# A change to a kernel

A Trainium2 kernel in raw Bass. Each change is traced through the code before it is run; then its result is given, and at the end why.

## The inputs

The reference program's inputs, by name, type and shape:

~~~text
x: float32 [2048, 128]
adj: int32 [2048, 2048]
L0_gnn_W: float32 [128, 128]
L0_gnn_b_W: float32 [128]
L0_gnn_a_vec: float32 [256]
L0_gnn_b_a: float32 [1]
L0_ffn_Wr: float32 [128, 64]
L0_ffn_br: float32 [64]
L0_ffn_W1: float32 [64, 128, 256]
L0_ffn_b1: float32 [64, 256]
L0_ffn_W2: float32 [64, 256, 128]
L0_ffn_b2: float32 [64, 128]
~~~

## The kernel

This version passes the check below. Parts that the changes do not touch are left out, as marked.

~~~python
from contextlib import ExitStack
import concourse.bass as bass
from concourse import mybir
def build(nc, x, adj, weights, biases, w1b, w2, b2, out):
    F32, BF16, I32, U32 = mybir.dt.float32, mybir.dt.bfloat16, mybir.dt.int32, mybir.dt.uint32
    ALU, ACT = mybir.AluOpType, mybir.ActivationFunctionType
    AX = mybir.AxisListType
    P = 128
    N, D = x.shape
    T = N // P
    E = b2.shape[0]
    HID = w2.shape[2] * P
    HB = HID // P
    TOPK = 2
    GRP = 4
    START = [0, 4, 8, 11, 14, T]
    NG = len(START) - 1
    SIZE = [START[q + 1] - START[q] for q in range(NG)]
    SLOT = [0, GRP, 0, 3, 6]
    COUNTED = 3
    CB = 4
    W1W = HID + HB
    ROW = D + 2
    ID_COL, GATE_COL = D, D + 1
    MAX_TILES = TOPK * N // P + E - 1
    U = 8
    UW = 4
    TILES = -(-MAX_TILES // U) * U
    assert TILES <= P and TILES % (2 * U) == 0
    EPS = 1e-5
    SLOPE = 0.2
    PENALTY = -(2.0 ** 53)
    SKIP = 1 << 20
    LOWEST = -3.0e38
    ctx = ExitStack()
    with ctx:
        def sb(name, shape, dt=F32):
            return ctx.enter_context(nc.sbuf_tensor(name, shape, dt))
        def sem(name):
            return ctx.enter_context(nc.semaphore(name))
        table = nc.dram_tensor("table", (E * N, ROW), F32, kind="Internal").ap()
        result = nc.dram_tensor("result", (TOPK * N, D), F32, kind="Internal").ap()
        arena = sb("arena", [P, 12 * N + 2 * T])
        def carver(at):
            def carve(width, *dims):
                view = arena[:, at[0]:at[0] + width]
                at[0] += width
                return view
            return carve
        carve = carver([0])
# ... lines 51 to 57 left out
        carve = carver([0])
        w1a = carve(E * W1W).rearrange("p (e w) -> p e w", e=E)
        rows_in = carve(U * ROW).rearrange("p (u w) -> p u w", u=U)
        xgT = carve(U * P).rearrange("p (u i) -> p u i", u=U)
        hT = carve(U * HB * P).rearrange("p (u b i) -> p u b i", u=U, b=HB)
        ys = carve(U * D).rearrange("p (u d) -> p u d", u=U)
        w1s = carve(UW * W1W).rearrange("p (u w) -> p u w", u=UW)
        t_rep = carve(3 * P).rearrange("p (k i) -> p k i", k=3)
        etab = carve(2 * P).bitcast(I32).rearrange("p (k i) -> p k i", k=2)
        skip = carve(P)
        crow, strow, tg, t_hot = (carve(E) for _ in range(4))
        t_junk = carve(2 * E).rearrange("p (k e) -> p k e", k=2)
        combT = arena[0:E, 2 * N:3 * N]
        zl = arena[:, 0:2 * N].rearrange("p (k t d) -> p k t d", k=TOPK, t=T)
# ... lines 72 to 74 left out
        w2s = sb("w2s", [P, E, HB, D])
        store_row = sb("store_row", [P, U], I32)
        rows_out = sb("rows_out", [P, T, TOPK, ROW])
        x2T = sb("x2T", [P, GRP * P])
        a2rep, bwrep, a2w = (x2T[:, k * P:(k + 1) * P] for k in range(3))
        ident = sb("ident", [P, P])
        before = sb("before", [P, P], BF16)
        upto = sb("upto", [P, P], BF16)
        ones = sb("ones", [P, P], BF16)
        iota_e = sb("iota_e", [P, E])
        iota_i = sb("iota_i", [P, E], I32)
        pidx_i = sb("pidx_i", [P, 1], I32)
        pidx = sb("pidx", [P, 1])
# ... lines 88 to 112 left out
        both = sb("both", [P, 2 * GRP, E], BF16)
# ... lines 114 to 125 left out
        comb = sb("comb", [P, T, E])
        fill = comb[:, :, :].rearrange("p t e -> p (t e)")[:, 0:ROW]
        ci = sb("ci", [E, 1], I32)
        ci2 = sb("ci2", [E, 1], I32)
        ntf = sb("ntf", [E, 1])
        ntrep = sb("ntrep", [E, P], BF16)
        t_e = sb("t_e", [P, 1])
        t_c = sb("t_c", [P, 1])
        t_s = sb("t_s", [P, 1])
        t_k = sb("t_k", [P, 1])
        t_last = sb("t_last", [P, 1])
        t_start = sb("t_start", [P, 1])
        t_ec = sb("t_ec", [P, 1])
        t_vals = sb("t_vals", [P, 3])
        bank = [ctx.enter_context(nc.psum_tensor(f"bank{i}", [P, 512], F32)) for i in range(8)]
        OB, M0, M1 = bank[4:6], bank[6], bank[7]
        d_x = [sem(f"d_x{i}") for i in range(4)]
        d_small = sem("d_small")
        d_w2 = sem("d_w2")
        d_adj = [sem(f"d_adj{i}") for i in range(4)]
        d_fill = sem("d_fill")
        d_put = sem("d_put")
        s_const = sem("s_const")
        s_pool = sem("s_pool")
        s_fill = sem("s_fill")
# ... lines 151 to 169 left out
        s_lk = sem("s_lk")
        s_pt = sem("s_pt")
        s_ea = sem("s_ea")
        s_o = sem("s_o")
# ... lines 174 to 198 left out
        s_tp = sem("s_tp")
        s_tt = sem("s_tt")
        s_tab = sem("s_tab")
        e_r = [sem(f"e_r{i}") for i in range(U)]
        e_put = [sem(f"e_put{i}") for i in range(U)]
        e_xt = sem("e_xt")
        e_xts = sem("e_xts")
        e_h = sem("e_h")
        e_ha = sem("e_ha")
        e_hb = sem("e_hb")
        e_y = sem("e_y")
        e_ys = sem("e_ys")
        e_id = sem("e_id")
# ... lines 212 to 215 left out
        d_w1 = sem("d_w1")
        s_nm2 = sem("s_nm2")
        e_wc = sem("e_wc")
        block = ctx.enter_context(nc.Block())
        def xp(u):
            return bank[u % 2][:, 0:P]
        def hp(u, b):
            return bank[2 + 2 * b + u % 2][:, 0:P]
        def yp(u):
            return bank[6 + u % 2][:, 0:D]
        def kept(q):
            return slice(SLOT[q], SLOT[q] + SIZE[q])
        def low(t):
            return low_r[:, t % 2, :]
        def numbers(engine, name):
            return [engine.alloc_register(f"{name}{u}") for u in range(U)]
        @block.sync
        def _(sp):
            xt = x.rearrange("(t p) d -> p t d", p=P)
            for c in range(4):
                sp.dma_start(xs[:, 4 * c:4 * c + 4, :], xt[:, 4 * c:4 * c + 4, :]).then_inc(d_x[c], 16)
            FILLS = 8
            padded = table.rearrange("(e n) w -> n e w", e=E)[0:P, :, :]
            for t in range(4, T):
                sp.wait_ge(s_lk, t - 3)
                if 4 <= t < 4 + FILLS:
                    e0, ne = (t - 4) * (E // FILLS), E // FILLS
                    if t == 4:
                        sp.wait_ge(s_fill, 3)
                    sp.dma_start(padded[:, e0:e0 + ne, :],
                                 fill.rearrange("p (e w) -> p e w", e=1).to_broadcast([P, ne, ROW])).then_inc(d_fill, 16)
                if t >= 12:
                    e0, ne = (t - 12) * (E // 4), E // 4
                    sp.dma_start(w2s[:, e0:e0 + ne, :, :], w2[:, e0:e0 + ne, :, :]).then_inc(d_w2, 16)
            CH = 8
            for c in range(E // CH):
                last = (c + 1) * CH * W1W
                if last <= 4 * N:
                    sp.wait_ge(s_lk, T)
                elif last <= 7 * N:
                    sp.wait_ge(s_pt, 4 * T)
                else:
                    sp.wait_ge(s_o, T)
                sp.dma_start(w1a[:, c * CH:(c + 1) * CH, :], w1b[:, c * CH:(c + 1) * CH, :]).then_inc(d_w1, 16)
            sp.wait_ge(s_tab, 3)
            first_row = numbers(sp, "first_row")
            sp.wait_ge(d_put, 16 * TOPK * T)
            sp.load(first_row, etab[0:1, 1, 0:U])
            for u in range(U):
                r = sp.snap(first_row[u], min_val=0, max_val=E * N - P)
                sp.dma_start(rows_in[:, u, :], table[bass.ds(r, P), :]).then_inc(e_r[u], 16)
            with sp.Fori(1, TILES // U) as i:
                sp.load(first_row, etab[0:1, 1, bass.ds(i * U, U)])
                for u in range(U):
                    r = sp.snap(first_row[u], min_val=0, max_val=E * N - P)
                    sp.wait_ge(e_ys, i * U + (u + 1 - U))
                    sp.wait_ge(e_id, i * U + (u + 1 - U))
                    sp.dma_start(rows_in[:, u, :], table[bass.ds(r, P), :]).then_inc(e_r[u], 16)
            for u in range(U):
                sp.wait_ge(e_put[u], 16 * (TILES // U))
            zt = result.rearrange("(k t p) d -> p k t d", k=TOPK, p=P)
            for c in range(4):
                for k in range(TOPK):
                    sp.dma_start(zl[:, k, 4 * c:4 * c + 4, :], zt[:, k, 4 * c:4 * c + 4, :]).then_inc(d_z[c], 16)
            ot = out.rearrange("(t p) d -> p t d", p=P)
            for c in range(4):
                sp.wait_ge(s_f2, c + 1)
                sp.dma_start(ot[:, 4 * c:4 * c + 4, :], xs[:, 4 * c:4 * c + 4, :]).then_inc(d_out, 16)
            sp.wait_ge(d_out, 64)
        @block.gpsimd
        def _(pool):
            def link(ins, n=[0]):
                n[0] += 1
                ins.then_inc(s_pl, 1)
                pool.wait_ge(s_pl, n[0])
            def load(t):
                if t >= 4:
                    pool.wait_ge(s_pen, t - 3)
                pool.dma_start(adj_r[:, t % 4, :], adj[t * P:(t + 1) * P, :]).then_inc(d_adj[t % 4], 16)
# ... lines 295 to 298 left out
            pool.memset(fill, 0.0).then_inc(s_fill, 1)
            pool.wait_ge(s_fill, 1)
            pool.memset(fill[:, ID_COL:ID_COL + 1].bitcast(I32), SKIP).then_inc(s_fill, 2)
# ... lines 302 to 307 left out
            pool.iota(iota_i[:, :], pattern=[[1, E]], base=0, channel_multiplier=0)
            pool.iota(ids[:, :, :], pattern=[[P, T], [N, TOPK]], base=0, channel_multiplier=1)
            link(pool.iota(pidx_i[:, :], pattern=[[1, 1]], base=0, channel_multiplier=1))
            pool.tensor_copy(iota_e[:, :], iota_i[:, :])
# ... lines 312 to 333 left out
            def place(q, t):
                pool.wait_ge(s_pos, q + 1)
                for k in range(TOPK):
                    pool.indirect_dma_start(table[:, :], bass.IndirectOffsetOnAxis(pos[:, t, k:k + 1], 0),
                                            rows_out[:, t, k, :], None).then_inc(d_put, 16)
            def combine(q):
                n = SIZE[q]
                if q >= 1:
                    pool.wait_ge(s_comb, q)
                for k in range(TOPK):
                    ins = pool.tensor_tensor(cm[:, k, 0:n, :], hot[:, k, kept(q), :],
                                             gate[:, k, kept(q)].rearrange("p (g e) -> p g e", e=1).to_broadcast([P, n, E]), ALU.mult)
                link(ins)
                pool.tensor_tensor(comb[:, START[q]:START[q + 1], :], cm[:, 0, 0:n, :], cm[:, 1, 0:n, :], ALU.add).then_inc(s_comb, 1)
            load(4)
            for s in range(T + 7):
# ... lines 350 to 353 left out
                if s == START[1] + 6:
                    pool.wait_ge(d_fill, 16 * 8)
# ... lines 356 to 364 left out
            for q in range(2, NG):
                combine(q)
            limit = pool.alloc_register("last_result_row")
            pool.reg_mov(limit, TOPK * N - 1)
            def store(u):
                pool.indirect_dma_start(result[:, :], bass.IndirectOffsetOnAxis(store_row[:, u:u + 1], 0),
                                        ys[:, u, :], None, bounds_check=limit, oob_is_err=False).then_inc(e_put[u], 16)
            rounds = 2
            for n in range(rounds * U):
                pool.wait_ge(e_ys, n + 1)
                pool.wait_ge(e_id, n + 1)
                store(n % U)
            tile = pool.alloc_register("tiles_stored")
            pool.reg_mov(tile, rounds * U + 1)
            with pool.Fori(1, TILES // (rounds * U)) as i:
                for n in range(rounds * U):
                    pool.wait_ge(e_ys, tile)
                    pool.wait_ge(e_id, tile)
                    pool.reg_add(tile, tile, 1)
                    store(n % U)
        @block.scalar
        def _(act):
# ... lines 387 to 438 left out
            def relu(u, n):
                act.wait_ge(e_h, n)
                act.activation(hT[:, u, 0, :], hp(u, 0), ACT.Relu, bias=w1s[:, u % UW, HID:HID + 1]).then_inc(e_ha, 1)
            def weigh(u, n, stored=None):
                act.wait_ge(e_y, n)
                if stored is not None:
                    act.wait_ge(e_put[u], stored)
                act.activation(ys[:, u, :], yp(u), ACT.Copy, scale=rows_in[:, u, GATE_COL:GATE_COL + 1]).then_inc(e_ys, 1)
            relu(0, 1)
            for u in range(U):
                relu((u + 1) % U, u + 2)
                weigh(u, u + 1)
            with act.Fori(1, TILES // U - 1) as i:
                for u in range(U):
                    relu((u + 1) % U, i * U + (u + 2))
                    weigh(u, i * U + (u + 1), i * 16)
            for u in range(U):
                if u < U - 1:
                    relu(u + 1, TILES - U + u + 2)
                weigh(u, TILES - U + u + 1, 16 * (TILES // U - 1))
# ... lines 459 to 462 left out
        def _(dve):
            chain = [0]
            def link(ins):
                chain[0] += 1
                ins.then_inc(s_dve, 1)
                dve.wait_ge(s_dve, chain[0])
# ... lines 469 to 605 left out
            dve.wait_ge(s_tp, 1)
            link(dve.tensor_scalar(ci[:, :], M0[0:E, 0:1], float(P - 1), None, ALU.add))
            dve.tensor_copy(crow[:, :], M0[:, E:2 * E])
            link(dve.tensor_scalar(ci2[:, :], ci[:, :], P.bit_length() - 1, None, ALU.arith_shift_right))
            link(dve.tensor_copy(ntf[:, :], ci2[:, :]))
            dve.tensor_copy(ntrep[:, :], ntf[:, :].to_broadcast([E, P])).then_inc(s_tt, 1)
            dve.wait_ge(s_tp, 2)
            link(dve.tensor_copy(strow[:, :], M0[:, 3 * E:4 * E]))
            link(dve.tensor_scalar(tg[:, :], M0[:, 2 * E:3 * E], pidx[:, :], None, ALU.is_le))
            link(dve.tensor_reduce(t_e[:, :], tg[:, :], AX.X, ALU.add))
            link(dve.tensor_scalar(t_hot[:, :], iota_e[:, :], t_e[:, :], None, ALU.is_equal))
            dve.tensor_tensor(t_junk[:, 0, :], t_hot[:, :], crow[:, :], ALU.mult)
            link(dve.tensor_tensor(t_junk[:, 1, :], t_hot[:, :], strow[:, :], ALU.mult))
            dve.tensor_reduce(t_c[:, :], t_junk[:, 0, :], AX.X, ALU.add)
            link(dve.tensor_reduce(t_s[:, :], t_junk[:, 1, :], AX.X, ALU.add))
            dve.tensor_scalar(t_last[:, :], t_c[:, :], float(-P), 0.0, ALU.add, ALU.max)
            link(dve.tensor_tensor(t_k[:, :], pidx[:, :], t_s[:, :], ALU.subtract))
            link(dve.tensor_scalar(t_k[:, :], t_k[:, :], float(P), None, ALU.mult))
            dve.tensor_scalar(t_ec[:, :], t_e[:, :], float(E - 1), None, ALU.min)
            link(dve.tensor_tensor(t_start[:, :], t_k[:, :], t_last[:, :], ALU.min))
            dve.tensor_copy(t_vals[:, 0:1], t_ec[:, :])
            dve.scalar_tensor_tensor(t_vals[:, 1:2], t_ec[:, :], float(N), t_start[:, :], ALU.mult, ALU.add)
            link(dve.tensor_tensor(t_vals[:, 2:3], t_k[:, :], t_start[:, :], ALU.subtract))
            dve.tensor_copy(t_rep[:, :, :], t_vals[:, :].rearrange("p (k o) -> p k o", o=1).to_broadcast([P, 3, P])).then_inc(s_tt, 1)
            dve.wait_ge(s_tp, 3)
            dve.tensor_copy(etab[:, :, :], M0[:, 0:2 * P].rearrange("p (k o) -> p k o", k=2)).then_inc(s_tab, 1)
            dve.tensor_scalar(skip[:, :], M0[:, 2 * P:3 * P], pidx[:, :], float(SKIP), ALU.is_gt, ALU.mult).then_inc(s_tab, 2)
            def take(u, n, t, e, stored=None):
                dve.wait_ge(e_xt, n)
                dve.tensor_copy(xgT[:, u, :], xp(u)).then_inc(e_xts, 1)
                e = dve.snap(e, min_val=0, max_val=E - 1)
                dve.tensor_copy(w1s[:, u % UW, :], w1a[:, bass.ds(e, 1), :].rearrange("p e w -> p (e w)")).then_inc(e_wc, 1)
                if stored is not None:
                    dve.wait_ge(e_put[u], stored)
                dve.tensor_tensor(store_row[:, u:u + 1], rows_in[:, u, ID_COL:ID_COL + 1].bitcast(I32), skip[:, t],
                                  ALU.add).then_inc(e_id, 1)
            def relu(u, n):
                dve.wait_ge(e_h, n)
                dve.tensor_scalar(hT[:, u, 1, :], hp(u, 1), w1s[:, u % UW, HID + 1:HID + 2], 0.0, ALU.add, ALU.max).then_inc(e_hb, 1)
            dve.wait_ge(s_tab, 3)
            dve.wait_ge(d_w1, 16 * (E // 8))
            expert = numbers(dve, "expert")
            dve.load(expert, etab[0:1, 0, 0:U])
            for u in range(U):
                take(u, u + 1, slice(u, u + 1), expert[u])
                if u:
                    relu(u - 1, u)
            with dve.Fori(1, TILES // U) as i:
                dve.load(expert, etab[0:1, 0, bass.ds(i * U, U)])
                for u in range(U):
                    take(u, i * U + (u + 1), bass.ds(i * U + u, 1), expert[u], i * 16)
                    relu((u - 1) % U, i * U + u)
            relu(U - 1, TILES)
# ... lines 659 to 669 left out
        def _(pe):
# ... lines 671 to 767 left out
            for n, c in enumerate(total):
                pe.matmul(M0[0:E, 0:1], c, ones[:, 0:1], start=(n == 0), stop=(n == len(total) - 1))
            for n, c in enumerate(total):
                ins = pe.matmul(M0[:, E:2 * E], ones[:, :], c, start=(n == 0), stop=(n == len(total) - 1))
            ins.then_inc(s_tp, 1)
            pe.wait_ge(s_tt, 1)
            pe.matmul(M0[:, 2 * E:3 * E], ntrep[:, :], upto[0:E, 0:E], start=True, stop=True)
            pe.matmul(M0[:, 3 * E:4 * E], ntrep[:, :], before[0:E, 0:E], start=True, stop=True).then_inc(s_tp, 1)
            pe.wait_ge(s_tt, 2)
            for k in range(3):
                ins = pe.matmul(M0[:, P * k:P * k + P], t_rep[:, k, :], ident[:, :], start=True, stop=True)
            ins.then_inc(s_tp, 1)
            def take(u, w):
                pe.wait_ge(e_r[u], w)
                pe.transpose(xp(u), rows_in[:, u, 0:D], ident[:, :]).then_inc(e_xt, 1)
            def up(u, n):
                pe.wait_ge(e_wc, n)
                for b in range(HB):
                    ins = pe.matmul(hp(u, b), w1s[:, u % UW, P * b:P * b + P], xgT[:, u, :], start=True, stop=True)
                ins.then_inc(e_h, 1)
            def down(u, n, e):
                e = pe.snap(e, min_val=0, max_val=E - 1)
                pe.wait_ge(e_ha, n)
                pe.wait_ge(e_hb, n)
                for b in range(HB):
                    ins = pe.matmul(yp(u), hT[:, u, b, :], w2s[:, bass.ds(e, 1), b, :].rearrange("p e d -> p (e d)"),
                                    start=(b == 0), stop=(b == HB - 1))
                ins.then_inc(e_y, 1)
            pe.wait_ge(d_w2, 16 * 4)
            pe.wait_ge(s_tab, 3)
            expert = numbers(pe, "expert")
            take(0, 16)
            take(1, 16)
            up(0, 1)
            more = numbers(pe, "expert_of_second_round")
            pe.load(expert, etab[0:1, 0, 0:U])
            for u in range(U):
                take((u + 2) % U, 16 if u + 2 < U else 32)
                up((u + 1) % U, u + 2)
                down(u, u + 1, expert[u])
            with pe.Fori(0, (TILES // U - 2) // 2) as i:
                pe.load(expert, etab[0:1, 0, bass.ds(i * 2 * U + U, U)])
                for n in range(2 * U):
                    if n == U:
                        pe.load(more, etab[0:1, 0, bass.ds(i * 2 * U + 2 * U, U)])
                    take((n + 2) % U, i * 32 + (32 + 16 * ((n + 2) // U)))
                    up((n + 1) % U, i * 2 * U + (U + n + 2))
                    down(n % U, i * 2 * U + (U + n + 1), expert[n] if n < U else more[n - U])
            pe.load(expert, etab[0:1, 0, TILES - U:TILES])
            for u in range(U):
                if u + 2 < U:
                    take(u + 2, 16 * (TILES // U))
                if u + 1 < U:
                    up(u + 1, TILES - U + u + 2)
                down(u, TILES - U + u + 1, expert[u])
            pe.wait_ge(e_ys, TILES)
# ... lines 824 to 834 left out
def kernel(**inputs):
# ... lines 836 to 853 left out
    aps = [nc.dram_tensor(f"in_{k}", v.shape, mybir.dt.from_np(v.dtype), kind="ExternalInput").ap() for k, v in arrays.items()]
    out = nc.dram_tensor("out", a["x"].shape, mybir.dt.float32, kind="ExternalOutput").ap()
# ... lines 856 to 859 left out
~~~

## The check

Each version is built for the chip and then run in the instruction-level simulator with its race detector on. The run must end, and the outputs must be finite and agree with the reference within bounds. A version can fail by a data race, a semaphore race, a deadlock, NaN or inf, wrong values, a read of memory that it has not written, or a refusal by the build. The simulator fills memory that was never written with NaN and refuses most reads of bytes that still belong to an earlier tile. The race detector takes semaphore waits and drains, with what follows from them, as order. Queue order serves between TensorE's matmuls and transposes, except in the row-tile case below; on another engine it does not order a compute instruction's write after an earlier compute instruction's read, whatever the distance. It also counts as data races, when nothing orders them, two engines on one PSUM bank and 32-partition quadrant, reads included; two matmuls from different row tiles of one tiling mode into one bank and quadrant; and two Pool instructions in which different Q7 cores both read or both write the same 16 partitions, the cores being counted from each operand's start partition. A wait on an engine's compute instruction covers its earlier compute instructions. Most reads of SBUF or PSUM bytes last written under another tensor's name are refused, padding included.

## Change 1, to the kernel above

~~~diff
--- before.py
+++ after.py
@@ -22,15 +22,15 @@
     W1W = HID + HB
     ROW = D + 2
     ID_COL, GATE_COL = D, D + 1
-    MAX_TILES = TOPK * N // P + E - 1
-    U = 8
-    UW = 4
-    TILES = -(-MAX_TILES // U) * U
-    assert TILES <= P and TILES % (2 * U) == 0
+    NB = TOPK * N // P
+    LAST = E - 1
+    PAIRS = NB + LAST
+    UH, UY, UW, UG = 4, 3, 8, 8
+    CHUNKS = [0, 8, 24, 40, 56, 72, 88, PAIRS]
+    assert PAIRS <= P
     EPS = 1e-5
     SLOPE = 0.2
     PENALTY = -(2.0 ** 53)
-    SKIP = 1 << 20
     LOWEST = -3.0e38
     ctx = ExitStack()
     with ctx:
@@ -38,7 +38,7 @@
             return ctx.enter_context(nc.sbuf_tensor(name, shape, dt))
         def sem(name):
             return ctx.enter_context(nc.semaphore(name))
-        table = nc.dram_tensor("table", (E * N, ROW), F32, kind="Internal").ap()
+        table = nc.dram_tensor("table", (E * N, ROW), I32, kind="Internal").ap()
         result = nc.dram_tensor("result", (TOPK * N, D), F32, kind="Internal").ap()
         arena = sb("arena", [P, 12 * N + 2 * T])
         def carver(at):
@@ -56,24 +56,29 @@
         h = carve(T * (D + 2)).rearrange("p (t d) -> p t d", t=T)
         pen = carve(N).bitcast(BF16).rearrange("p (s n) -> p s n", s=2)
         carve = carver([0])
-        w1a = carve(E * W1W).rearrange("p (e w) -> p e w", e=E)
-        rows_in = carve(U * ROW).rearrange("p (u w) -> p u w", u=U)
-        xgT = carve(U * P).rearrange("p (u i) -> p u i", u=U)
-        hT = carve(U * HB * P).rearrange("p (u b i) -> p u b i", u=U, b=HB)
-        ys = carve(U * D).rearrange("p (u d) -> p u d", u=U)
+        y_all = carve(NB * D).rearrange("p (b d) -> p b d", b=NB)
+        rows_in = carve(NB * ROW).rearrange("p (b w) -> p b w", b=NB)
+        xT_all = carve(NB * P)
+        hT = carve(UH * HB * P).rearrange("p (u b i) -> p u b i", u=UH, b=HB)
         w1s = carve(UW * W1W).rearrange("p (u w) -> p u w", u=UW)
-        t_rep = carve(3 * P).rearrange("p (k i) -> p k i", k=3)
-        etab = carve(2 * P).bitcast(I32).rearrange("p (k i) -> p k i", k=2)
-        skip = carve(P)
-        crow, strow, tg, t_hot = (carve(E) for _ in range(4))
-        t_junk = carve(2 * E).rearrange("p (k e) -> p k e", k=2)
-        combT = arena[0:E, 2 * N:3 * N]
-        zl = arena[:, 0:2 * N].rearrange("p (k t d) -> p k t d", k=TOPK, t=T)
+        r_sums = carve(4 * PAIRS).rearrange("p (k i) -> p k i", k=4)
+        etab = carve(3 * PAIRS).bitcast(I32)
+        etab_pe = etab[0:1, 0:2 * PAIRS].rearrange("p (i k) -> p i k", k=2)
+        etab_y = etab[0:1, 2 * PAIRS:3 * PAIRS]
+        blk_i, blk_s = (carve(PAIRS).bitcast(I32) for _ in range(2))
+        blk_f, blk, lo, hi, above, mask = (carve(PAIRS) for _ in range(6))
+        w_later, w_here = (carve(NB)[0:E, :] for _ in range(2))
+        in_block = carve(P)[0:E, :]
+        gidx_f = carve(NB)
+        gidx = carve(NB).bitcast(I32)
+        edge_i, edge_s = (carve(4).bitcast(I32)[0:E, :] for _ in range(2))
+        edge, edge_f, tiles, span = (carve(4)[0:E, :] for _ in range(4))
+        combT = carve(N)[0:E, :]
+        zl = xT_all.rearrange("p (k t d) -> p k t d", k=TOPK, t=T)
         xh, xhT = z_r[:, 1, :].rearrange("p (t d) -> p t d", t=T), z_r[:, 2, :]
         s8 = sb("s8", [P, T])
         xs = sb("xs", [P, T, D])
         w2s = sb("w2s", [P, E, HB, D])
-        store_row = sb("store_row", [P, U], I32)
         rows_out = sb("rows_out", [P, T, TOPK, ROW])
         x2T = sb("x2T", [P, GRP * P])
         a2rep, bwrep, a2w = (x2T[:, k * P:(k + 1) * P] for k in range(3))
@@ -81,8 +86,12 @@
         before = sb("before", [P, P], BF16)
         upto = sb("upto", [P, P], BF16)
         ones = sb("ones", [P, P], BF16)
-        iota_e = sb("iota_e", [P, E])
-        iota_i = sb("iota_i", [P, E], I32)
+        iota_p = sb("iota_p", [P, P])
+        iota_i = sb("iota_i", [P, P], I32)
+        iota_e, iota_b, iota_t = iota_p[:, 0:E], iota_p[:, 0:NB], iota_p[:, 0:PAIRS]
+        ones_f = sb("ones_f", [E, P])
+        before_f = sb("before_f", [E, E])
+        upto_f = sb("upto_f", [E, E])
         pidx_i = sb("pidx_i", [P, 1], I32)
         pidx = sb("pidx", [P, 1])
         ids = sb("ids", [P, T, TOPK], I32)
@@ -124,30 +133,15 @@
         cm = rk
         nm2 = sb("nm2", [P, T])
         comb = sb("comb", [P, T, E])
-        fill = comb[:, :, :].rearrange("p t e -> p (t e)")[:, 0:ROW]
-        ci = sb("ci", [E, 1], I32)
-        ci2 = sb("ci2", [E, 1], I32)
-        ntf = sb("ntf", [E, 1])
-        ntrep = sb("ntrep", [E, P], BF16)
-        t_e = sb("t_e", [P, 1])
-        t_c = sb("t_c", [P, 1])
-        t_s = sb("t_s", [P, 1])
-        t_k = sb("t_k", [P, 1])
-        t_last = sb("t_last", [P, 1])
-        t_start = sb("t_start", [P, 1])
-        t_ec = sb("t_ec", [P, 1])
-        t_vals = sb("t_vals", [P, 3])
         bank = [ctx.enter_context(nc.psum_tensor(f"bank{i}", [P, 512], F32)) for i in range(8)]
         OB, M0, M1 = bank[4:6], bank[6], bank[7]
         d_x = [sem(f"d_x{i}") for i in range(4)]
         d_small = sem("d_small")
         d_w2 = sem("d_w2")
         d_adj = [sem(f"d_adj{i}") for i in range(4)]
-        d_fill = sem("d_fill")
         d_put = sem("d_put")
         s_const = sem("s_const")
         s_pool = sem("s_pool")
-        s_fill = sem("s_fill")
         s_prep = sem("s_prep")
         s_stat = sem("s_stat")
         s_rstd = sem("s_rstd")
@@ -197,82 +191,66 @@
         s_b2 = sem("s_b2")
         s_base = sem("s_base")
         s_tp = sem("s_tp")
-        s_tt = sem("s_tt")
         s_tab = sem("s_tab")
-        e_r = [sem(f"e_r{i}") for i in range(U)]
-        e_put = [sem(f"e_put{i}") for i in range(U)]
+        s_edge = sem("s_edge")
+        s_where = sem("s_where")
+        s_gidx = sem("s_gidx")
+        s_mask = sem("s_mask")
+        s_zero = sem("s_zero")
+        s_tri = sem("s_tri")
+        e_g = [sem(f"e_g{i}") for i in range(UG)]
+        e_w = [sem(f"e_w{i}") for i in range(UW)]
         e_xt = sem("e_xt")
         e_xts = sem("e_xts")
         e_h = sem("e_h")
         e_ha = sem("e_ha")
         e_hb = sem("e_hb")
         e_y = sem("e_y")
+        e_acc = sem("e_acc")
         e_ys = sem("e_ys")
-        e_id = sem("e_id")
+        e_put = sem("e_put")
         d_z = [sem(f"d_z{i}") for i in range(4)]
         s_f1 = sem("s_f1")
         s_f2 = sem("s_f2")
         d_out = sem("d_out")
-        d_w1 = sem("d_w1")
         s_nm2 = sem("s_nm2")
-        e_wc = sem("e_wc")
         block = ctx.enter_context(nc.Block())
-        def xp(u):
-            return bank[u % 2][:, 0:P]
-        def hp(u, b):
-            return bank[2 + 2 * b + u % 2][:, 0:P]
-        def yp(u):
-            return bank[6 + u % 2][:, 0:D]
+        def hp(p, b):
+            return bank[p % UH][:, P * b:P * b + P]
+        def yp(p):
+            return bank[4 + p % UY][:, 0:D]
+        def xp(b):
+            return bank[7][:, P * (b % 2):P * (b % 2) + P]
         def kept(q):
             return slice(SLOT[q], SLOT[q] + SIZE[q])
         def low(t):
             return low_r[:, t % 2, :]
-        def numbers(engine, name):
-            return [engine.alloc_register(f"{name}{u}") for u in range(U)]
+        def load_pairs(engine, name, p, table, width):
+            c = CHUNKS.index(p)
+            regs = [engine.alloc_register(f"{name}{i}") for i in range(width * (CHUNKS[c + 1] - p))]
+            engine.load(regs, table)
+            return regs
         @block.sync
         def _(sp):
             xt = x.rearrange("(t p) d -> p t d", p=P)
             for c in range(4):
                 sp.dma_start(xs[:, 4 * c:4 * c + 4, :], xt[:, 4 * c:4 * c + 4, :]).then_inc(d_x[c], 16)
-            FILLS = 8
-            padded = table.rearrange("(e n) w -> n e w", e=E)[0:P, :, :]
-            for t in range(4, T):
+            for t in range(8, T):
                 sp.wait_ge(s_lk, t - 3)
-                if 4 <= t < 4 + FILLS:
-                    e0, ne = (t - 4) * (E // FILLS), E // FILLS
-                    if t == 4:
-                        sp.wait_ge(s_fill, 3)
-                    sp.dma_start(padded[:, e0:e0 + ne, :],
-                                 fill.rearrange("p (e w) -> p e w", e=1).to_broadcast([P, ne, ROW])).then_inc(d_fill, 16)
-                if t >= 12:
-                    e0, ne = (t - 12) * (E // 4), E // 4
-                    sp.dma_start(w2s[:, e0:e0 + ne, :, :], w2[:, e0:e0 + ne, :, :]).then_inc(d_w2, 16)
-            CH = 8
-            for c in range(E // CH):
-                last = (c + 1) * CH * W1W
-                if last <= 4 * N:
-                    sp.wait_ge(s_lk, T)
-                elif last <= 7 * N:
-                    sp.wait_ge(s_pt, 4 * T)
-                else:
-                    sp.wait_ge(s_o, T)
-                sp.dma_start(w1a[:, c * CH:(c + 1) * CH, :], w1b[:, c * CH:(c + 1) * CH, :]).then_inc(d_w1, 16)
-            sp.wait_ge(s_tab, 3)
-            first_row = numbers(sp, "first_row")
-            sp.wait_ge(d_put, 16 * TOPK * T)
-            sp.load(first_row, etab[0:1, 1, 0:U])
-            for u in range(U):
-                r = sp.snap(first_row[u], min_val=0, max_val=E * N - P)
-                sp.dma_start(rows_in[:, u, :], table[bass.ds(r, P), :]).then_inc(e_r[u], 16)
-            with sp.Fori(1, TILES // U) as i:
-                sp.load(first_row, etab[0:1, 1, bass.ds(i * U, U)])
-                for u in range(U):
-                    r = sp.snap(first_row[u], min_val=0, max_val=E * N - P)
-                    sp.wait_ge(e_ys, i * U + (u + 1 - U))
-                    sp.wait_ge(e_id, i * U + (u + 1 - U))
-                    sp.dma_start(rows_in[:, u, :], table[bass.ds(r, P), :]).then_inc(e_r[u], 16)
-            for u in range(U):
-                sp.wait_ge(e_put[u], 16 * (TILES // U))
+                e0, ne = (t - 8) * (E // 8), E // 8
+                sp.dma_start(w2s[:, e0:e0 + ne, :, :], w2[:, e0:e0 + ne, :, :]).then_inc(d_w2, 16)
+            sp.wait_ge(s_tab, 1)
+            for p in range(PAIRS):
+                if p in CHUNKS:
+                    c0, c1 = p, CHUNKS[CHUNKS.index(p) + 1]
+                    expert = load_pairs(sp, f"sp{p}_", p, etab_pe[:, c0:c1, 0], 1)
+                if p >= UW:
+                    sp.wait_ge(e_h, p - UW + 1)
+                    sp.wait_ge(e_ha, p - UW + 1)
+                    sp.wait_ge(e_hb, p - UW + 1)
+                e = sp.snap(expert[p - c0], min_val=0, max_val=E - 1)
+                sp.dma_start(w1s[:, p % UW, :], w1b[:, bass.ds(e, 1), :].rearrange("p e w -> p (e w)")).then_inc(e_w[p % UW], 16)
+            sp.wait_ge(e_put, 16 * NB)
             zt = result.rearrange("(k t p) d -> p k t d", k=TOPK, p=P)
             for c in range(4):
                 for k in range(TOPK):
@@ -296,19 +274,16 @@
             link(pool.memset(ident[:, :], 0.0))
             pool.affine_select(out=ident[:, :], in_=ident[:, :], compare_op=ALU.not_equal, fill=1.0,
                                base=0, pattern=[[-1, P]], channel_multiplier=1).then_inc(s_const, 1)
-            pool.memset(fill, 0.0).then_inc(s_fill, 1)
-            pool.wait_ge(s_fill, 1)
-            pool.memset(fill[:, ID_COL:ID_COL + 1].bitcast(I32), SKIP).then_inc(s_fill, 2)
             pool.memset(h[:, :, D + 1:D + 2], 1.0).then_inc(s_pool, 1)
             link(pool.memset(ones[:, :], 1.0))
             pool.affine_select(out=before[:, :], in_=ones[:, :], compare_op=ALU.is_gt, fill=0.0,
                                base=0, pattern=[[1, P]], channel_multiplier=-1).then_inc(s_pool, 1)
             pool.affine_select(out=upto[:, :], in_=ones[:, :], compare_op=ALU.is_ge, fill=0.0,
                                base=0, pattern=[[1, P]], channel_multiplier=-1).then_inc(s_pool, 1)
-            pool.iota(iota_i[:, :], pattern=[[1, E]], base=0, channel_multiplier=0)
+            pool.iota(iota_i[:, :], pattern=[[1, P]], base=0, channel_multiplier=0)
             pool.iota(ids[:, :, :], pattern=[[P, T], [N, TOPK]], base=0, channel_multiplier=1)
             link(pool.iota(pidx_i[:, :], pattern=[[1, 1]], base=0, channel_multiplier=1))
-            pool.tensor_copy(iota_e[:, :], iota_i[:, :])
+            pool.tensor_copy(iota_p[:, :], iota_i[:, :])
             pool.tensor_copy(pidx[:, :], pidx_i[:, :])
             pool.memset(cnt[:, 0, :], 0.0).then_inc(s_pool, 1)
             for c in range(4):
@@ -335,7 +310,7 @@
                 pool.wait_ge(s_pos, q + 1)
                 for k in range(TOPK):
                     pool.indirect_dma_start(table[:, :], bass.IndirectOffsetOnAxis(pos[:, t, k:k + 1], 0),
-                                            rows_out[:, t, k, :], None).then_inc(d_put, 16)
+                                            rows_out[:, t, k, :].bitcast(I32), None).then_inc(d_put, 16)
             def combine(q):
                 n = SIZE[q]
                 if q >= 1:
@@ -346,13 +321,14 @@
                 link(ins)
                 pool.tensor_tensor(comb[:, START[q]:START[q + 1], :], cm[:, 0, 0:n, :], cm[:, 1, 0:n, :], ALU.add).then_inc(s_comb, 1)
             load(4)
+            pool.memset(ones_f[:, :], 1.0)
+            pool.tensor_copy(before_f[:, :], before[0:E, 0:E])
+            pool.tensor_copy(upto_f[:, :], upto[0:E, 0:E]).then_inc(s_tri, 1)
             for s in range(T + 7):
                 if 0 <= s - 3 < T:
                     rstd_of(s - 3)
                 if s + 5 < T:
                     load(s + 5)
-                if s == START[1] + 6:
-                    pool.wait_ge(d_fill, 16 * 8)
                 for q in range(NG):
                     z = START[q + 1]
                     if s == z + 5 and q < COUNTED:
@@ -362,26 +338,19 @@
                             place(q, START[q] + j)
                     if q < 2 and s == z + 6:
                         combine(q)
+            pool.wait_ge(s_gidx, 1)
+            pool.wait_ge(d_put, 16 * TOPK * T)
+            for b in range(NB):
+                if b >= UG:
+                    pool.wait_ge(e_g[b % UG], 16 * (b // UG))
+                pool.indirect_dma_start(rows_in[:, b, :].bitcast(I32), None, table[:, :],
+                                        bass.IndirectOffsetOnAxis(gidx[:, b:b + 1], 0)).then_inc(e_g[b % UG], 16)
             for q in range(2, NG):
                 combine(q)
-            limit = pool.alloc_register("last_result_row")
-            pool.reg_mov(limit, TOPK * N - 1)
-            def store(u):
-                pool.indirect_dma_start(result[:, :], bass.IndirectOffsetOnAxis(store_row[:, u:u + 1], 0),
-                                        ys[:, u, :], None, bounds_check=limit, oob_is_err=False).then_inc(e_put[u], 16)
-            rounds = 2
-            for n in range(rounds * U):
-                pool.wait_ge(e_ys, n + 1)
-                pool.wait_ge(e_id, n + 1)
-                store(n % U)
-            tile = pool.alloc_register("tiles_stored")
-            pool.reg_mov(tile, rounds * U + 1)
-            with pool.Fori(1, TILES // (rounds * U)) as i:
-                for n in range(rounds * U):
-                    pool.wait_ge(e_ys, tile)
-                    pool.wait_ge(e_id, tile)
-                    pool.reg_add(tile, tile, 1)
-                    store(n % U)
+            for b in range(NB):
+                pool.wait_ge(e_ys, b + 1)
+                pool.indirect_dma_start(result[:, :], bass.IndirectOffsetOnAxis(rows_in[:, b, ID_COL:ID_COL + 1].bitcast(I32), 0),
+                                        y_all[:, b, :], None).then_inc(e_put, 16)
         @block.scalar
         def _(act):
             act.dma_start(wts[:, :], weights).then_inc(d_small, 16)
@@ -436,26 +405,28 @@
                         route_a(q)
                     if s == START[q + 1] + 5:
                         route_b(q)
-            def relu(u, n):
-                act.wait_ge(e_h, n)
-                act.activation(hT[:, u, 0, :], hp(u, 0), ACT.Relu, bias=w1s[:, u % UW, HID:HID + 1]).then_inc(e_ha, 1)
-            def weigh(u, n, stored=None):
-                act.wait_ge(e_y, n)
-                if stored is not None:
-                    act.wait_ge(e_put[u], stored)
-                act.activation(ys[:, u, :], yp(u), ACT.Copy, scale=rows_in[:, u, GATE_COL:GATE_COL + 1]).then_inc(e_ys, 1)
-            relu(0, 1)
-            for u in range(U):
-                relu((u + 1) % U, u + 2)
-                weigh(u, u + 1)
-            with act.Fori(1, TILES // U - 1) as i:
-                for u in range(U):
-                    relu((u + 1) % U, i * U + (u + 2))
-                    weigh(u, i * U + (u + 1), i * 16)
-            for u in range(U):
-                if u < U - 1:
-                    relu(u + 1, TILES - U + u + 2)
-                weigh(u, TILES - U + u + 1, 16 * (TILES // U - 1))
+            for k in range(2):
+                act.activation(y_all[:, 16 * k:16 * k + 16, :],
+                               ident[:, :].rearrange("p (b d) -> p b d", b=1).to_broadcast([P, 16, D]), ACT.Copy, scale=0.0).then_inc(s_zero, 1)
+            def x_evac(b):
+                act.wait_ge(e_xt, b + 1)
+                act.activation(xT_all[:, P * b:P * b + P], xp(b), ACT.Copy).then_inc(e_xts, 1)
+            def relu(p):
+                act.wait_ge(e_h, p + 1)
+                act.activation(hT[:, p % UH, 0, :], hp(p, 0), ACT.Relu, bias=w1s[:, p % UW, HID:HID + 1]).then_inc(e_ha, 1)
+            def weigh(b):
+                act.wait_ge(e_acc, b + LAST + 1)
+                act.activation(y_all[:, b, :], y_all[:, b, :], ACT.Copy, scale=rows_in[:, b, GATE_COL:GATE_COL + 1]).then_inc(e_ys, 1)
+            x_evac(0)
+            x_evac(1)
+            for p in range(PAIRS):
+                relu(p)
+                if p + 2 < NB:
+                    x_evac(p + 2)
+                if p >= LAST + 2:
+                    weigh(p - LAST - 2)
+            weigh(NB - 2)
+            weigh(NB - 1)
             for q in range(NG):
                 act.wait_ge(s_ct, q + 1)
                 act.activation(combT[:, START[q] * P:START[q + 1] * P], bank[q][0:E, 0:SIZE[q] * P], ACT.Copy).then_inc(s_cts, 1)
@@ -603,59 +574,65 @@
                         top2(q)
                     if s == START[q + 1] + 6:
                         place(q)
+            c_e, o_e, end_e = (edge[:, k:k + 1] for k in range(3))
+            n_e, p_e, pend_e, w_e = (tiles[:, k:k + 1] for k in range(4))
             dve.wait_ge(s_tp, 1)
-            link(dve.tensor_scalar(ci[:, :], M0[0:E, 0:1], float(P - 1), None, ALU.add))
-            dve.tensor_copy(crow[:, :], M0[:, E:2 * E])
-            link(dve.tensor_scalar(ci2[:, :], ci[:, :], P.bit_length() - 1, None, ALU.arith_shift_right))
-            link(dve.tensor_copy(ntf[:, :], ci2[:, :]))
-            dve.tensor_copy(ntrep[:, :], ntf[:, :].to_broadcast([E, P])).then_inc(s_tt, 1)
+            dve.tensor_copy(c_e, M0[0:E, 0:1]).then_inc(s_edge, 1)
             dve.wait_ge(s_tp, 2)
-            link(dve.tensor_copy(strow[:, :], M0[:, 3 * E:4 * E]))
-            link(dve.tensor_scalar(tg[:, :], M0[:, 2 * E:3 * E], pidx[:, :], None, ALU.is_le))
-            link(dve.tensor_reduce(t_e[:, :], tg[:, :], AX.X, ALU.add))
-            link(dve.tensor_scalar(t_hot[:, :], iota_e[:, :], t_e[:, :], None, ALU.is_equal))
-            dve.tensor_tensor(t_junk[:, 0, :], t_hot[:, :], crow[:, :], ALU.mult)
-            link(dve.tensor_tensor(t_junk[:, 1, :], t_hot[:, :], strow[:, :], ALU.mult))
-            dve.tensor_reduce(t_c[:, :], t_junk[:, 0, :], AX.X, ALU.add)
-            link(dve.tensor_reduce(t_s[:, :], t_junk[:, 1, :], AX.X, ALU.add))
-            dve.tensor_scalar(t_last[:, :], t_c[:, :], float(-P), 0.0, ALU.add, ALU.max)
-            link(dve.tensor_tensor(t_k[:, :], pidx[:, :], t_s[:, :], ALU.subtract))
-            link(dve.tensor_scalar(t_k[:, :], t_k[:, :], float(P), None, ALU.mult))
-            dve.tensor_scalar(t_ec[:, :], t_e[:, :], float(E - 1), None, ALU.min)
-            link(dve.tensor_tensor(t_start[:, :], t_k[:, :], t_last[:, :], ALU.min))
-            dve.tensor_copy(t_vals[:, 0:1], t_ec[:, :])
-            dve.scalar_tensor_tensor(t_vals[:, 1:2], t_ec[:, :], float(N), t_start[:, :], ALU.mult, ALU.add)
-            link(dve.tensor_tensor(t_vals[:, 2:3], t_k[:, :], t_start[:, :], ALU.subtract))
-            dve.tensor_copy(t_rep[:, :, :], t_vals[:, :].rearrange("p (k o) -> p k o", o=1).to_broadcast([P, 3, P])).then_inc(s_tt, 1)
+            dve.tensor_copy(edge[:, 1:3], M0[0:E, 1:3])
+            dve.tensor_copy(edge_i[:, 0:2], M0[0:E, 1:3])
+            link(dve.tensor_scalar(edge_i[:, 2:3], M0[0:E, 2:3], float(P - 1), None, ALU.add))
+            link(dve.tensor_scalar(edge_s[:, 0:3], edge_i[:, 0:3], P.bit_length() - 1, None, ALU.arith_shift_right))
+            link(dve.tensor_copy(edge_f[:, 0:3], edge_s[:, 0:3]))
+            dve.tensor_tensor(n_e, edge_f[:, 2:3], edge_f[:, 0:1], ALU.subtract).then_inc(s_edge, 1)
+            dve.scalar_tensor_tensor(span[:, 0:1], edge_f[:, 1:2], float(-P), end_e, ALU.mult, ALU.add)
+            link(dve.tensor_scalar(w_e, c_e, -1.0, float(N), ALU.mult, ALU.add))
+            dve.tensor_scalar(w_later, iota_b[0:E, :], edge_f[:, 1:2], w_e, ALU.is_gt, ALU.mult)
+            dve.tensor_scalar(w_here, iota_b[0:E, :], edge_f[:, 1:2], w_e, ALU.is_equal, ALU.mult)
+            dve.tensor_scalar(in_block, iota_p[0:E, :], span[:, 0:1], None, ALU.is_ge).then_inc(s_where, 1)
             dve.wait_ge(s_tp, 3)
-            dve.tensor_copy(etab[:, :, :], M0[:, 0:2 * P].rearrange("p (k o) -> p k o", k=2)).then_inc(s_tab, 1)
-            dve.tensor_scalar(skip[:, :], M0[:, 2 * P:3 * P], pidx[:, :], float(SKIP), ALU.is_gt, ALU.mult).then_inc(s_tab, 2)
-            def take(u, n, t, e, stored=None):
-                dve.wait_ge(e_xt, n)
-                dve.tensor_copy(xgT[:, u, :], xp(u)).then_inc(e_xts, 1)
-                e = dve.snap(e, min_val=0, max_val=E - 1)
-                dve.tensor_copy(w1s[:, u % UW, :], w1a[:, bass.ds(e, 1), :].rearrange("p e w -> p (e w)")).then_inc(e_wc, 1)
-                if stored is not None:
-                    dve.wait_ge(e_put[u], stored)
-                dve.tensor_tensor(store_row[:, u:u + 1], rows_in[:, u, ID_COL:ID_COL + 1].bitcast(I32), skip[:, t],
-                                  ALU.add).then_inc(e_id, 1)
-            def relu(u, n):
-                dve.wait_ge(e_h, n)
-                dve.tensor_scalar(hT[:, u, 1, :], hp(u, 1), w1s[:, u % UW, HID + 1:HID + 2], 0.0, ALU.add, ALU.max).then_inc(e_hb, 1)
-            dve.wait_ge(s_tab, 3)
-            dve.wait_ge(d_w1, 16 * (E // 8))
-            expert = numbers(dve, "expert")
-            dve.load(expert, etab[0:1, 0, 0:U])
-            for u in range(U):
-                take(u, u + 1, slice(u, u + 1), expert[u])
-                if u:
-                    relu(u - 1, u)
-            with dve.Fori(1, TILES // U) as i:
-                dve.load(expert, etab[0:1, 0, bass.ds(i * U, U)])
-                for u in range(U):
-                    take(u, i * U + (u + 1), bass.ds(i * U + u, 1), expert[u], i * 16)
-                    relu((u - 1) % U, i * U + u)
-            relu(U - 1, TILES)
+            link(dve.tensor_copy(tiles[:, 1:3], M0[0:E, 3:5]))
+            dve.tensor_scalar(r_sums[0:E, 0, :], iota_t[0:E, :], pend_e, c_e, ALU.is_ge, ALU.mult)
+            dve.tensor_scalar(r_sums[0:E, 1, :], iota_t[0:E, :], p_e, c_e, ALU.is_ge, ALU.mult)
+            dve.tensor_scalar(r_sums[0:E, 2, :], iota_t[0:E, :], pend_e, n_e, ALU.is_ge, ALU.mult)
+            dve.tensor_scalar(r_sums[0:E, 3, :], iota_t[0:E, :], pend_e, None, ALU.is_ge).then_inc(s_edge, 1)
+            dve.wait_ge(s_tp, 4)
+            link(dve.scalar_tensor_tensor(gidx_f, iota_b, float(P), M1[:, 0:NB], ALU.mult, ALU.add))
+            dve.tensor_scalar(gidx, gidx_f, pidx[:, :], None, ALU.add).then_inc(s_gidx, 1)
+            dve.wait_ge(s_tp, 5)
+            o_p, end_p, first_p, e_p = (bank[0][:, k * PAIRS:(k + 1) * PAIRS] for k in range(4))
+            dve.tensor_copy(blk_i, o_p)
+            dve.tensor_scalar(etab_pe[:, :, 0], e_p[0:1, :], float(E - 1), None, ALU.min)
+            link(dve.tensor_tensor(blk_f, iota_t, first_p, ALU.subtract))
+            link(dve.tensor_scalar(blk_s, blk_i, P.bit_length() - 1, None, ALU.arith_shift_right))
+            link(dve.tensor_tensor(blk, blk_s, blk_f, ALU.add))
+            dve.tensor_scalar(etab_pe[:, :, 1], blk[0:1, :], float(NB - 1), float(P), ALU.min, ALU.mult)
+            dve.tensor_scalar(etab_y, blk[0:1, :], float(NB - 1), None, ALU.min).then_inc(s_tab, 1)
+            dve.scalar_tensor_tensor(lo, blk, float(-P), o_p, ALU.mult, ALU.add)
+            link(dve.scalar_tensor_tensor(hi, blk, float(-P), end_p, ALU.mult, ALU.add))
+            link(dve.tensor_scalar(above, lo, pidx[:, :], None, ALU.is_le))
+            dve.scalar_tensor_tensor(mask, hi, pidx[:, :], above, ALU.is_gt, ALU.mult).then_inc(s_mask, 1)
+            dve.wait_ge(s_mask, 1)
+            def relu(p):
+                dve.wait_ge(e_h, p + 1)
+                dve.tensor_scalar(hT[:, p % UH, 1, :], hp(p, 1), w1s[:, p % UW, HID + 1:HID + 2], 0.0, ALU.add, ALU.max).then_inc(e_hb, 1)
+            def gather(p, b):
+                dve.wait_ge(e_y, p + 1)
+                if p:
+                    dve.wait_ge(e_acc, p)
+                b = dve.snap(b, min_val=0, max_val=NB - 1)
+                y = y_all[:, bass.ds(b, 1), :].rearrange("p b d -> p (b d)")
+                dve.scalar_tensor_tensor(y, yp(p), mask[:, p:p + 1], y, ALU.mult, ALU.add).then_inc(e_acc, 1)
+            dve.wait_ge(s_zero, 2)
+            relu(0)
+            relu(1)
+            for p in range(PAIRS):
+                if p in CHUNKS:
+                    c0, c1 = p, CHUNKS[CHUNKS.index(p) + 1]
+                    block_of = load_pairs(dve, f"dve{p}_", p, etab_y[:, c0:c1], 1)
+                if p + 2 < PAIRS:
+                    relu(p + 2)
+                gather(p, block_of[p - c0])
             for q in range(NG):
                 base(q)
             for c in range(4):
@@ -766,61 +743,60 @@
                         route_c(q)
             total = earlier(NG)
             for n, c in enumerate(total):
-                pe.matmul(M0[0:E, 0:1], c, ones[:, 0:1], start=(n == 0), stop=(n == len(total) - 1))
-            for n, c in enumerate(total):
-                ins = pe.matmul(M0[:, E:2 * E], ones[:, :], c, start=(n == 0), stop=(n == len(total) - 1))
+                ins = pe.matmul(M0[0:E, 0:1], c, ones[:, 0:1], start=(n == 0), stop=(n == len(total) - 1))
             ins.then_inc(s_tp, 1)
-            pe.wait_ge(s_tt, 1)
-            pe.matmul(M0[:, 2 * E:3 * E], ntrep[:, :], upto[0:E, 0:E], start=True, stop=True)
-            pe.matmul(M0[:, 3 * E:4 * E], ntrep[:, :], before[0:E, 0:E], start=True, stop=True).then_inc(s_tp, 1)
-            pe.wait_ge(s_tt, 2)
-            for k in range(3):
-                ins = pe.matmul(M0[:, P * k:P * k + P], t_rep[:, k, :], ident[:, :], start=True, stop=True)
-            ins.then_inc(s_tp, 1)
-            def take(u, w):
-                pe.wait_ge(e_r[u], w)
-                pe.transpose(xp(u), rows_in[:, u, 0:D], ident[:, :]).then_inc(e_xt, 1)
-            def up(u, n):
-                pe.wait_ge(e_wc, n)
+            pe.wait_ge(s_tri, 1)
+            pe.wait_ge(s_edge, 1)
+            pe.matmul(M0[0:E, 1:2], before_f[:, :], edge[:, 0:1], start=True, stop=True)
+            pe.matmul(M0[0:E, 2:3], upto_f[:, :], edge[:, 0:1], start=True, stop=True).then_inc(s_tp, 1)
+            pe.wait_ge(s_edge, 2)
+            pe.matmul(M0[0:E, 3:4], before_f[:, :], tiles[:, 0:1], start=True, stop=True)
+            pe.matmul(M0[0:E, 4:5], upto_f[:, :], tiles[:, 0:1], start=True, stop=True).then_inc(s_tp, 1)
+            pe.wait_ge(s_where, 1)
+            pe.matmul(M1[:, 0:NB], ones_f[:, :], w_later, start=True, stop=False)
+            pe.matmul(M1[:, 0:NB], in_block, w_here, start=False, stop=True).then_inc(s_tp, 1)
+            pe.wait_ge(s_edge, 3)
+            pe.matmul(bank[0][:, 0:4 * PAIRS], ones_f[:, :], r_sums[0:E, :, :].rearrange("e k i -> e (k i)"), start=True, stop=True).then_inc(s_tp, 1)
+            def take(b):
+                pe.wait_ge(e_g[b % UG], 16 * (b // UG + 1))
+                if b >= 2:
+                    pe.wait_ge(e_xts, b - 1)
+                pe.transpose(xp(b), rows_in[:, b, 0:D], ident[:, :]).then_inc(e_xt, 1)
+            def up(p, column):
+                pe.wait_ge(e_w[p % UW], 16 * (p // UW + 1))
+                pe.wait_ge(e_xts, min(p, NB - 1) + 1)
+                column = pe.snap(column, min_val=0, max_val=(NB - 1) * P)
                 for b in range(HB):
-                    ins = pe.matmul(hp(u, b), w1s[:, u % UW, P * b:P * b + P], xgT[:, u, :], start=True, stop=True)
+                    ins = pe.matmul(hp(p, b), w1s[:, p % UW, P * b:P * b + P], xT_all[:, bass.ds(column, P)], start=True, stop=True)
                 ins.then_inc(e_h, 1)
-            def down(u, n, e):
+            def down(p, e):
                 e = pe.snap(e, min_val=0, max_val=E - 1)
-                pe.wait_ge(e_ha, n)
-                pe.wait_ge(e_hb, n)
+                pe.wait_ge(e_ha, p + 1)
+                pe.wait_ge(e_hb, p + 1)
+                if p >= UY:
+                    pe.wait_ge(e_acc, p - UY + 1)
                 for b in range(HB):
-                    ins = pe.matmul(yp(u), hT[:, u, b, :], w2s[:, bass.ds(e, 1), b, :].rearrange("p e d -> p (e d)"),
+                    ins = pe.matmul(yp(p), hT[:, p % UH, b, :], w2s[:, bass.ds(e, 1), b, :].rearrange("p e d -> p (e d)"),
                                     start=(b == 0), stop=(b == HB - 1))
                 ins.then_inc(e_y, 1)
-            pe.wait_ge(d_w2, 16 * 4)
-            pe.wait_ge(s_tab, 3)
-            expert = numbers(pe, "expert")
-            take(0, 16)
-            take(1, 16)
-            up(0, 1)
-            more = numbers(pe, "expert_of_second_round")
-            pe.load(expert, etab[0:1, 0, 0:U])
-            for u in range(U):
-                take((u + 2) % U, 16 if u + 2 < U else 32)
-                up((u + 1) % U, u + 2)
-                down(u, u + 1, expert[u])
-            with pe.Fori(0, (TILES // U - 2) // 2) as i:
-                pe.load(expert, etab[0:1, 0, bass.ds(i * 2 * U + U, U)])
-                for n in range(2 * U):
-                    if n == U:
-                        pe.load(more, etab[0:1, 0, bass.ds(i * 2 * U + 2 * U, U)])
-                    take((n + 2) % U, i * 32 + (32 + 16 * ((n + 2) // U)))
-                    up((n + 1) % U, i * 2 * U + (U + n + 2))
-                    down(n % U, i * 2 * U + (U + n + 1), expert[n] if n < U else more[n - U])
-            pe.load(expert, etab[0:1, 0, TILES - U:TILES])
-            for u in range(U):
-                if u + 2 < U:
-                    take(u + 2, 16 * (TILES // U))
-                if u + 1 < U:
-                    up(u + 1, TILES - U + u + 2)
-                down(u, TILES - U + u + 1, expert[u])
-            pe.wait_ge(e_ys, TILES)
+            pe.wait_ge(d_w2, 16 * 8)
+            pe.wait_ge(s_tab, 1)
+            pe.wait_ge(s_mask, 1)
+            pair = load_pairs(pe, "pe0_", 0, etab_pe[:, 0:CHUNKS[1], :].rearrange("p i k -> p (i k)"), 2)
+            for b in range(3):
+                take(b)
+            up(0, pair[1])
+            up(1, pair[3])
+            for p in range(PAIRS):
+                if p + 3 < NB:
+                    take(p + 3)
+                if p + 2 < PAIRS:
+                    if p + 2 in CHUNKS:
+                        c0, c1 = p + 2, CHUNKS[CHUNKS.index(p + 2) + 1]
+                        pair += load_pairs(pe, f"pe{c0}_", c0, etab_pe[:, c0:c1, :].rearrange("p i k -> p (i k)"), 2)
+                    up(p + 2, pair[2 * (p + 2) + 1])
+                down(p, pair[2 * p])
+            pe.wait_ge(e_acc, PAIRS)
             for q in range(NG):
                 pe.wait_ge(s_comb, q + 1)
                 for g in range(SIZE[q]):
~~~

### Trace

1. The diff, hunk by hunk.
- Constants: `NB`, `LAST`, `PAIRS`, `UH, UY, UW, UG = 4, 3, 8, 8` and `CHUNKS` replace the tiles. `SKIP` goes.
- `table` becomes I32.
- The second arena layout is redrawn: `w1a` goes, and `y_all`, `xT_all`, `r_sums`, `mask`, `gidx` and others come. `combT` and `zl` move.
- SBUF: `iota_p`, `ones_f`, `before_f`, `upto_f` come. `fill`, `ci`, the `t_*` columns and `store_row` go.
- Semaphores: `s_edge`, `s_where`, `s_gidx`, `s_mask`, `s_zero`, `s_tri`, `e_g`, `e_w`, `e_acc` come. `e_put` becomes a single one.
- PSUM: `hp` moves to banks 0-3 with both halves in one bank, `yp` to banks 4-6, `xp` to two halves of bank 7.
- sync: fills and row loads go, and per-pair weight loads come.
- Pool: 32 gathers, then 32 scatters.
- ACT: zeroing, `x_evac`, `relu`, `weigh`.
- DVE: new tables, `relu`, masked accumulation in `gather`.
- PE: new prefix sums, `take`, `up`, `down`.

2. Sizes. The four groups of four tiles give T = 16, so N = 2048. `zl` over 2N columns gives D = 128. `hT` halves 0 and 1 give HB = 2, HID = 256, W1W = 258. The CHUNKS ending after 88 and the old assertion fit E = 64, so NB = 32, LAST = 63, PAIRS = 95.
The carve runs: 4096, 8256, 12352, 13376, 15440, 15820 (`r_sums`), 16105 (`etab`), 16865 (masks), 17057, 17145, then `combT` to 19193. The arena has 24608 columns, so the layout fits. `bank[0][:, 0:4 * PAIRS]` is 380 columns of 512.

3. Do the table values come out right? `before_f` gives the exclusive prefix and `upto_f` the inclusive one. Per expert, n = ceil(end/128) - floor(o/128). The sum is 32 plus the number of unaligned boundaries, at most 95. For pair i, counting experts with `pend_e` ≤ i gives its expert, `first_p` and `o_p`. `blk` is (o>>7) + i - first. A padding pair has o = end = 4096, so lo = hi and its mask is 0. Its expert clamps to 63 and its block to 31. An empty expert also masks to zero. The values hold.

4. Does `gidx` address only written rows? Sorted position j needs eN + j - o_e, which is j plus the sum of (N - c) over experts with end ≤ j. `w_later` covers blocks beyond end>>7, and `in_block` times `w_here` covers the block that holds end. Every one of the 4096 positions maps to a placed row, so the missing padding fill is not needed. Pool has `pool.wait_ge(d_put, 16 * TOPK * T)` before the first gather, which closes it.

5. Are the DVE chains ordered? `c_e` increments `s_edge`; PE waits for 1 before its increment of `s_tp` to 2, and DVE waits for that. `edge_i`, `edge_s`, `edge_f` are linked. `n_e` raises `s_edge` to 2 after the reads of M0, so PE's next M0 writes are ordered. `w_e` is linked before `w_later`. `blk_i` is covered by the link on `blk_f`. `lo` is covered by the link on `hi`. No instruction takes two PSUM tensors: `gather` reads `yp` from PSUM and `y` from SBUF. `up(0)` overwrites bank 0 only after `pe.wait_ge(s_mask, 1)`. This part is sound.

6. Can the pair loop deadlock? PE at p = 0: `take(3)` needs `e_xts` 2, and ACT does `x_evac(0)` and `x_evac(1)` first. `up(2)` needs 3, which ACT gives after `relu(0)`; that needs only `up(0)`. `down(0)` needs both relus of 0. DVE does `relu(2)` before `gather(0)`, and `up(2)` precedes `down(0)`. In the middle, p = 70: ACT's `weigh(5)` needs `e_acc` 69, the gathers through 68, whose down matmuls need earlier gathers and relus through 68, already issued. At the end `weigh(31)` needs 95 = PAIRS. No cycle.

7. Is a block scaled before its last addition? The last pair of block b is at most b + 63, and `weigh(b)` waits for `e_acc` b + 64. Sound. `hT` slot p % 4: `up(p)` follows `down(p - 3)`, so a relu that saw `e_h` p + 1 follows `down(p - 4)`. `w1s[:, p % UW, :]` is reloaded only after `e_h`, `e_ha`, `e_hb` of p - 8. `yp` is reused after `e_acc` p - 2, which covers pair p - 3. Sound.

8. Who orders the readers of one `hp` bank? `return bank[p % UH][:, P * b:P * b + P]` puts hp(0, 0) in bank 0 columns 0-127 and hp(0, 1) in bank 0 columns 128-255. PE increments `e_h` after both. ACT: `act.wait_ge(e_h, p + 1)`, then reads `hp(p, 0)`. DVE: `dve.wait_ge(e_h, p + 1)`, then reads `hp(p, 1)`. For p = 0 both wait for 1. Does any wait separate them? Before `relu(0)` DVE waits on `s_mask` and `s_zero`, and ACT waits on `e_xt`. `e_ha` is never awaited by DVE and `e_hb` never by ACT. The two reads are unordered, on all four quadrants of bank 0. The Trainium skill's PSUM page says a ScalarE read together with a VectorE read on one bank and quadrant raises a collision even at disjoint columns. The check counts reads too. The version before had `bank[2 + 2 * b + u % 2]`, one bank per reader; here that separation is gone. This recurs at p = 50 in bank 2 and at p = 94, also in bank 2.

9. Does bank 7 fare better? `xp(0)` and `xp(1)` are halves of bank 7. `take(0)` raises `e_xt` to 1 and ACT reads bank 7 in `x_evac(0)`. `take(1)` has only its `e_g[1]` wait, since `if b >= 2` skips the other. So PE writes bank 7 with nothing ordering it against that read. `take(2)` waits for `e_xts` 1, leaving `x_evac(1)` open against its write. This is a second conflict of the same kind, earlier in the program.

10. Remaining places. ACT's zeroing of arena 0:2N follows its phase 1 work; bodies such as `attend`, `route_b` and `penalty` are left out. Registers are allocated per chunk, up to 190 on PE; the Trainium skill does not say how many the builder accepts, so some risk of refusal stays open.

11. Weighing. The routing arithmetic, slot reuse and semaphore counts hold. Two PSUM bank conflicts have no ordering wait: PE against ACT in bank 7 from the second transpose, and ACT against DVE in banks 0-3 on every pair. Both are present on any schedule. The forecast is a data race through a PSUM bank conflict, first in bank 7.

Verdict before the run: it fails with a data race (chance of passing: 4 in 100).

### Result

The version failed with a data race.

~~~text
PsumBankConflict: PSUM bank conflict (core 0): PE WRITE(bank7) and the earlier Activation READ(bank7) both use PSUM bank 7, partitions 0-31, and nothing orders them: the earlier instruction is Activation instruction #184 and engine PE is only synchronized with Activation instructions through #181.
Prior Instruction I-1976 : ACT Activation wait:S[e_xt]>=1 out=[dt.float32@arena_set+8256:[[24608, 128], [1, 128]]] in=[dt.float32@bank7_set:[[512, 128], [1, 128]], 0, 1, 0] func=ActivationFunctionType.Copy  update:S[e_xts]++1
Current Instruction I-5042 :  PE Matmult wait:S[e_g1]>=16 out=[dt.float32@bank7_set+128:[[512, 128], [1, 128]]] in=[dt.float32@ident_set:[[128, 128], [1, 128]], dt.float32@arena_set+4226:[[24608, 128], [1, 128]]] start_tensor_calc=True stop_tensor_calc=True is_transpose=True tile_size=(128, 128) tile_position=(0, 0)  update:S[e_xt]++1
~~~

## Trying a fix

Step 9 found it: Activation #184 is `x_evac(0)` reading bank 7, and I-5042, waiting on `e_g1` only, is `take(1)` writing there. Repair needs separate `xp` banks, and separate `hp` banks for the readers in step 8. Eight banks suffice with two per role.

~~~diff
--- before.py
+++ after.py
@@ -26,5 +26,5 @@
     LAST = E - 1
     PAIRS = NB + LAST
-    UH, UY, UW, UG = 4, 3, 8, 8
+    UH, UY, UW, UG = 4, 2, 8, 8
     CHUNKS = [0, 8, 24, 40, 56, 72, 88, PAIRS]
     assert PAIRS <= P
@@ -217,9 +217,9 @@
         block = ctx.enter_context(nc.Block())
         def hp(p, b):
-            return bank[p % UH][:, P * b:P * b + P]
+            return bank[2 * b + p % 2][:, 0:P]
         def yp(p):
             return bank[4 + p % UY][:, 0:D]
         def xp(b):
-            return bank[7][:, P * (b % 2):P * (b % 2) + P]
+            return bank[6 + b % 2][:, 0:P]
         def kept(q):
             return slice(SLOT[q], SLOT[q] + SIZE[q])
@@ -766,4 +766,7 @@
                 pe.wait_ge(e_w[p % UW], 16 * (p // UW + 1))
                 pe.wait_ge(e_xts, min(p, NB - 1) + 1)
+                if p >= 2:
+                    pe.wait_ge(e_ha, p - 1)
+                    pe.wait_ge(e_hb, p - 1)
                 column = pe.snap(column, min_val=0, max_val=(NB - 1) * P)
                 for b in range(HB):
~~~

ACT reads `hp` in banks 0-1, DVE in 2-3; `yp` keeps 4-5 and `xp` alternates 6-7. The existing `e_xts` and `e_acc` counts cover reuse after two. Reusing `hp` after two pairs needs the new waits: `up(p)` waits for the relus of p - 2, which need only work that PE issued earlier, so no cycle appears. The remaining risk is a fault hidden behind the first, in the accumulation or in the left-out tail. Chance of passing: 83 in 100.

The patched version passed the check.

The check confirms the build, the absence of races and the values; the patched version was not run on a chip. The patch cures the reported fault: `take(1)` now writes bank 7 while `x_evac(0)` reads bank 6, and each later `take` waits on `e_xts` for the copy that last read its bank. It also leaves each PSUM bank of the pair loop with one reading engine, which answers step 8. Separate banks are one repair for the transposes, not the only one: by the code, letting `take(b)` wait for `e_xts` at `b` would order bank 7 too. It gives up the third `yp` buffer and the four-deep `hp` buffering, since `up(p)` now waits for the relus of p - 2. No run tested the `hp` hunk alone, so its need rests on the code.

## Why change 1 failed

The check and the Trainium skill's PSUM page count by bank and quadrant, so disjoint columns give no protection. In the earlier kernel `bank[u % 2]` kept neighbouring transposes apart, and `up` waited for `e_wc`, which DVE raised after copying `xp`, before a bank was reused.

A chip could meet this fault too: the page measures such overlaps as an error with mostly wrong read data. Whether these accesses overlap there was not run.

The trace in hindsight. The forecast was right, and step 9 decided it: the message names exactly its pair.

Step 8's conflict, ACT and DVE reading two halves of one `hp` bank, holds by the code, but no run reported it; the patched version removes it. Step 10's register doubt is settled, since the build went through. The left-out bodies, such as `attend` and `route_b`, remain unseen, but the verdict did not rest on them.

To carry over. When a change packs two PSUM buffers into one bank, treat the bank and quadrant as the shared resource: look for a wait between each engine's access to one half and any other engine's access to the other, including the first trips where an `if b >= 2:` guard skips the wait.
